# A change to a kernel

A Trainium2 kernel in raw Bass. Each change is traced through the code before it is run; then its result is given, and at the end why.

## The inputs

The reference program's inputs, by name, type and shape:

~~~text
x: float32 [16, 256, 32, 32]
L0_conv_Wp: float32 [768, 256]
L0_conv_bp: float32 [768]
L0_conv_Wo: float32 [256, 256]
L0_conv_bo: float32 [256]
L1_conv_norm_w: float32 [256]
L1_conv_norm_b: float32 [256]
L1_conv_qkv_w: float32 [768, 256]
L1_conv_proj_w: float32 [256, 256]
L1_conv_proj_b: float32 [256]
~~~

## The kernel

This version passes the check below. Parts that the changes do not touch are left out, as marked.

~~~python
import numpy as np
import concourse.bass as bass
import concourse.mybir as mybir
from contextlib import ExitStack
F32 = mybir.dt.float32
F32R = mybir.dt.float32r
ALU = mybir.AluOpType
ACT = mybir.ActivationFunctionType
AX = mybir.AxisListType
P = 128
B, C, HW = 16, 256, 32 * 32
HEADS, D = 4, 64
CC = C // P
JT = HW // P
HALF = 512
IT = HALF // P
GROUPS = 8
GSIZE = C // GROUPS
EPS = 1e-5
Q_SCALE = D ** -0.5
L1_SCALE = C ** -0.5
LEAD = 5
LAG = 2
POOL_NORM = (0,)
PRO, BODY, LAST = "prologue", "body", "last"
LOOPS = B - 1
def heads(*hs):
    return [("H", h, c) for h in hs for c in range(2)]
L1_UNITS = [("L", 0, 0), ("L", 0, 1)]
NEXT_TILES = [(("H", 2, 0), it) for it in range(IT)] + [(("H", 2, 1), 0)]
def tiles_of(units, gen):
    return [(u, it, gen) for u in units for it in range(IT)]
def make_slots(kind):
    if kind == PRO:
        lead_in, units, gap = 17, heads(0, 1), None
        fill = {0: "w0", 1: "w1", 2: "w2", 3: "w3", 4: "w4", 5: "w5",
                6: "Q0", 7: "K0", 8: "Va", 9: "Vb", 10: "Q1", 11: "K1"}
        do = {2: ["x0"], 4: ["x1"], 13: ["VS"]}
    elif kind == BODY:
        lead_in, units, gap = 0, heads(2, 3, 0, 1) + L1_UNITS, None
        fill = {5: "Q0", 6: "K0", 10: "Va", 11: "Vb", 12: "Q1", 13: "K1", 19: "W0", 20: "W1",
                22: "G1", 23: "G2", 25: "g0", 26: "g1", 28: "va", 29: "vb"}
        do = {0: ["x0"], 3: ["x1"], 8: ["O0"], 18: ["VS", "O1"], 21: ["s0"], 22: ["s1"],
              24: ["h0"], 25: ["h1"]}
    else:
        lead_in, units, gap = 0, heads(2, 3) + L1_UNITS, (16, 15)
        fill = {19: "W0", 20: "W1", 22: "G1", 23: "G2", 24: "g0", 25: "g1", 26: "va", 27: "vb"}
        do = {8: ["O0"], 18: ["O1"], 20: ["s0"], 21: ["s1"], 24: ["h0", "h1"]}
    real = tiles_of(units, 0)
    order = [None] * lead_in + real
    if gap:
        order = order[:gap[0]] + [None] * gap[1] + order[gap[0]:]
    following = [] if kind == LAST else [(u, it, 1) for u, it in NEXT_TILES]
    slots = []
    for s, t in enumerate(order):
        a = s + LEAD
        ahead = order[a] if a < len(order) else (following[a - len(order)] if a - len(order) < len(following) else None)
        slots.append(dict(tile=t, score=ahead, fill=fill.get(s), do=do.get(s, [])))
    return slots
SLOTS = {k: make_slots(k) for k in (PRO, BODY, LAST)}
def value_slots(slots, s):
    out = [s - LAG] if s >= LAG and slots[s - LAG]["tile"] else []
    if s == len(slots) - 1:
        out += [k for k in range(s - LAG + 1, s + 1) if slots[k]["tile"]]
    return out
def finished(slots, s):
    return [slots[k]["tile"][0] for k in value_slots(slots, s) if slots[k]["tile"][1] == IT - 1]
def ring_order(kind):
    out = []
    for sl in SLOTS[kind]:
        out += [sl["score"]] if sl["score"] else []
        out += [sl["fill"]] if sl["fill"] else []
    return out
def softmax_order(kind):
    out = [] if kind == PRO else [(*NEXT_TILES[-1], 0)]
    for sl in SLOTS[kind][:-1]:
        out += [sl["score"]] if sl["score"] else []
    return out
def per_slot(kind, of):
    return [x for s in range(len(SLOTS[kind])) for x in of(SLOTS[kind], s)]
def jts(slots, k):
    u, it, _ = slots[k]["tile"]
    return [(u, 2 * it), (u, 2 * it + 1)]
def order_of(pick):
    return {k: pick(k) for k in (PRO, BODY, LAST)}
def done_fills(kind, skip=()):
    return [sl["fill"] for sl in SLOTS[kind] if sl["fill"] and sl["fill"] not in skip]
def tasks(kind, names):
    return [d for sl in SLOTS[kind] for d in sl["do"] if d in names]
NO_HI = ("W0", "W1", "G1", "G2")
ORDER = {
    "ring_full": order_of(ring_order),
    "t_full": order_of(lambda k: per_slot(k, lambda sl, s: jts(sl, s) if sl[s]["tile"] else [])),
    "pv_done": order_of(lambda k: per_slot(k, lambda sl, s: [j for v in value_slots(sl, s) for j in jts(sl, v)])),
    "max_done": order_of(softmax_order),
    "exp_done": order_of(softmax_order),
    "rden_done": order_of(softmax_order),
    "norm_act": order_of(lambda k: [t for t in softmax_order(k) if t[1] not in POOL_NORM]),
    "norm_pool": order_of(lambda k: [t for t in softmax_order(k) if t[1] in POOL_NORM]),
    "hi_done": order_of(lambda k: done_fills(k, NO_HI)),
    "lo_done": order_of(done_fills),
    "acc_lower": order_of(lambda k: [u for u in per_slot(k, finished) if u[0] == "H"]),
    "acc_done": order_of(lambda k: per_slot(k, finished)),
    "split_hi": order_of(lambda k: tasks(k, ("x0", "x1", "VS", "O0", "O1", "h0", "h1"))),
    "split_lo": order_of(lambda k: tasks(k, ("x0", "x1", "O0", "O1", "h0", "h1"))),
    "v3_lo": order_of(lambda k: tasks(k, ("VS",))),
    "h_done": order_of(lambda k: tasks(k, ("h0", "h1"))),
    "stats_done": order_of(lambda k: tasks(k, ("s0", "s1"))),
    "dev_done": order_of(lambda k: ["dev"] if k != PRO else []),
    "rstd_done": order_of(lambda k: ["rstd"] if k != PRO else []),
}
assert len(ORDER["ring_full"][BODY]) % 2 == 0
class At:
    def __init__(self, kind, n):
        self.kind, self.n = kind, n
    def base(self, name):
        o = ORDER[name]
        if self.kind == PRO:
            return 0
        if self.kind == BODY:
            return self.n * len(o[BODY]) + len(o[PRO])
        return LOOPS * len(o[BODY]) + len(o[PRO])
    def back(self, name, key):
        before = [BODY] if self.kind == LAST else [PRO, BODY]
# ... lines 125 to 127 left out
    def of(self, name, key, previous=False):
        if previous:
            return self.base(name) - self.back(name, key)
        return self.base(name) + ORDER[name][self.kind].index(key) + 1
    def of_tile(self, name, tile):
        if tile in ORDER[name][self.kind]:
            return self.of(name, tile)
        return self.of(name, (tile[0], tile[1], 1), previous=True)
# ... lines 136 to 138 left out
def build_program(nc, x, Wp, bp, Wo, bo, norm_w, norm_b, qkv_w, proj_w, proj_b, out):
# ... lines 140 to 142 left out
    with ctx:
        def sb(name, shape, dt=F32):
            return ctx.enter_context(nc.sbuf_tensor(name, shape, dt))
        def sem(name):
            return ctx.enter_context(nc.semaphore(name))
        x_stage = sb("x_stage", [P, HW])
        resid = sb("resid", [P, CC, HW])
# ... lines 150 to 156 left out
        pt_hi = sb("pt_hi", [P, 4, HALF], F32R)
        pt_lo = sb("pt_lo", [P, 4, HALF], F32R)
        o_f = sb("o_f", [P, CC, HW])
# ... lines 160 to 171 left out
        bias0 = sb("bias0", [P, 3, CC])
        vecs = sb("vecs", [P, 4, CC])
# ... lines 174 to 195 left out
        ring = [ctx.enter_context(nc.psum_tensor(f"ring{i}", [P, HW], F32)) for i in range(2)]
        tbank = [ctx.enter_context(nc.psum_tensor(f"tbank{i}", [P, HALF], F32)) for i in range(2)]
        acc = [ctx.enter_context(nc.psum_tensor(f"acc{i}", [P, HALF], F32)) for i in range(2)]
        S = {name: sem(name) for name in ORDER}
        ring_full, t_full, pv_done = S["ring_full"], S["t_full"], S["pv_done"]
        max_done, exp_done, rden_done = S["max_done"], S["exp_done"], S["rden_done"]
        norm_act, norm_pool = S["norm_act"], S["norm_pool"]
        hi_done, lo_done, acc_lower, acc_done = S["hi_done"], S["lo_done"], S["acc_lower"], S["acc_done"]
        split_hi, split_lo, v3_lo, h_done = S["split_hi"], S["split_lo"], S["v3_lo"], S["h_done"]
        stats_done, dev_done, rstd_done = S["stats_done"], S["dev_done"], S["rstd_done"]
        thi_done, tlo_done = sem("thi_done"), sem("tlo_done")
# ... lines 207 to 211 left out
        CHAIN = 5
        block = ctx.enter_context(nc.Block())
        def buf(unit, it):
            return unit[2] * IT + it
        def image_passes(kind, n):
            return 0 if kind == PRO else n if kind == BODY else LOOPS
# ... lines 218 to 220 left out
        def projections(kind, n):
            return 1 if kind == PRO else n + 2
        def sp_part(sp, kind, n):
# ... lines 224 to 250 left out
            if kind == BODY:
                sp.wait_ge(split_lo, at.base("split_lo"))
                load_x(n + 1, 0)
            if kind != LAST:
                sp.wait_ge(split_lo, at.of("split_lo", "x0"))
                load_x(0 if kind == PRO else n + 1, 1)
                duplicate_k(0)
# ... lines 258 to 260 left out
            if kind != PRO:
                image = n if kind == BODY else B - 1
                for u in L1_UNITS:
                    sp.wait_ge(acc_done, at.of("acc_done", u))
                    cols = slice(u[2] * HALF, u[2] * HALF + HALF)
                    for cc in range(CC):
                        sp.dma_start(out_t[image, cc, :, cols], resid[:, cc, cols]).then_inc(stored, 16)
            if kind == LAST:
                sp.wait_ge(stored, B * 4 * 16)
            else:
                if kind == BODY:
                    sp.wait_ge(stored, (n + 1) * 4 * 16)
                for cc in range(CC):
                    sp.dma_start(resid[:, cc, :], x_t[0 if kind == PRO else n + 1, cc]).then_inc(resid_loaded, 16)
        def pe_part(pe, kind, n):
            at = At(kind, n)
# ... lines 277 to 283 left out
            def take_ring(key):
# ... lines 285 to 293 left out
                elif previous and old[:2] == NEXT_TILES[-1]:
                    pe.wait_ge(exp_done, at.of("exp_done", (*old[:2], 0)))
                else:
                    pe.wait_ge(exp_done, at.of("exp_done", old, previous))
                return ring[at.ring_buffer(key)]
            def scores(tile):
                (layer, h, c), it, gen = tile
                dst = take_ring(tile)
                q = slice((c * IT + it) * P, (c * IT + it + 1) * P)
                if layer == "H":
                    if c == 0 and it == 0 and h % 2 == 0:
                        pe.wait_ge(lo_done, at.of("lo_done", f"K{h // 2}"))
                        pe.wait_ge(k_dup[h // 2], projections(kind, n) * 4 * 16)
                    for j in range(2):
                        keys = slice(j * HALF, (j + 1) * HALF)
                        last = products(dst[:, keys], [(q_st[:, h, q], k_hh[:, h, keys]),
                                                       (q_st[:, h, q], k_ll[:, h, keys])])
                else:
                    if c == 0 and it == 0:
                        pe.wait_ge(lo_done, at.of("lo_done", "g1"))
                    for j in range(2):
                        keys = slice(j * HALF, (j + 1) * HALF)
                        last = products(dst[:, keys], [
                            (l[:, cc, q], r[:, cc, keys]) for cc in range(CC)
                            for l, r in ((og_hi, chan_hi), (og_hi, chan_lo), (og_lo, chan_hi))])
                last.then_inc(ring_full, 1)
# ... lines 320 to 326 left out
            def by_token(dst, half, w_hi, w_lo):
# ... lines 328 to 332 left out
                return last
            def filler(name):
                dst = take_ring(name)
                if name in ("w0", "w1"):
                    if name == "w0":
                        pe.wait_ge(w_loaded, 15 * 16)
                        pe.wait_ge(const_made, 5)
                    cc = int(name[1])
                    for t in range(6):
                        last = nc.tensor.transpose(dst[:, t * P:(t + 1) * P], raw_wp[:, t, cc * P:(cc + 1) * P], ident[:, :])
                elif name in ("w2", "w3"):
                    raw = raw_wo if name == "w2" else raw_pj
                    for cc in range(CC):
                        for a in range(2):
                            last = nc.tensor.transpose(dst[:, cc * C + a * P:cc * C + (a + 1) * P],
                                                       raw[:, a, cc * P:(cc + 1) * P], ident[:, :])
                elif name == "w4":
                    for m in range(CC):
                        last = products(dst[:, m * C:(m + 1) * C], [
                            (raw_l1[:, a, m * P:(m + 1) * P], raw_l1[:, 2 + a, :]) for a in range(2)])
                elif name == "w5":
                    pe.wait_ge(lo_done, at.of("lo_done", "w3"))
                    for m in range(CC):
                        last = products(dst[:, m * C:(m + 1) * C], [
                            (raw_l1[:, 4 + a, m * P:(m + 1) * P], pj_t[:, a, :]) for a in range(2)])
                elif name[0] in "QK":
                    t, pair = "QK".index(name[0]), int(name[1])
                    pe.wait_ge(split_hi, at.of("split_hi", "x1"))
                    pe.wait_ge(split_lo, at.of("split_lo", "x1"))
                    cols = slice(pair * P, (pair + 1) * P)
                    last = by_channel(dst, [wp_hi[:, cc, t, cols] for cc in range(CC)],
                                      [wp_lo[:, cc, t, cols] for cc in range(CC)], chan_hi, chan_lo)
                elif name[0] == "V":
                    last = by_token(dst, "ab".index(name[1]), [wp_hi[:, cc, 2, :] for cc in range(CC)],
                                    [wp_lo[:, cc, 2, :] for cc in range(CC)])
                elif name[0] == "W":
                    pe.wait_ge(split_hi, at.of("split_hi", "O1"))
                    pe.wait_ge(split_lo, at.of("split_lo", "O1"))
                    cols = slice(int(name[1]) * P, (int(name[1]) + 1) * P)
                    last = by_channel(dst, [wo_hi[:, cc, cols] for cc in range(CC)],
                                      [wo_lo[:, cc, cols] for cc in range(CC)], og_hi, og_lo)
                elif name == "G1":
                    pe.wait_ge(stats_done, at.of("stats_done", "s1"))
                    last = products(dst[:, 0:CC], [(gmean[:, :], mv[:, :, 0])])
                elif name == "G2":
                    pe.wait_ge(dev_done, at.of("dev_done", "dev"))
                    last = products(dst[:, 0:CC], [(gmean[:, :], spread[:, :])])
                elif name[0] == "g":
                    pe.wait_ge(split_hi, at.of("split_hi", "h1"))
                    pe.wait_ge(split_lo, at.of("split_lo", "h1"))
                    cols = slice(int(name[1]) * P, (int(name[1]) + 1) * P)
                    last = by_channel(dst, [a_hi[:, cc, cols] for cc in range(CC)],
                                      [a_lo[:, cc, cols] for cc in range(CC)], chan_hi, chan_lo)
                else:
                    last = by_token(dst, "ab".index(name[1]), [b_hi[:, cc, :] for cc in range(CC)],
                                    [b_lo[:, cc, :] for cc in range(CC)])
                last.then_inc(ring_full, 1)
            def transposes(s):
                u, it, _ = slots[s]["tile"]
                if it == 0:
                    pe.wait_ge(norm_act, at.of_tile("norm_act", (u, IT - 1, 0)))
                    pe.wait_ge(norm_pool, at.of_tile("norm_pool", (u, max(POOL_NORM), 0)))
                for u, jt in jts(slots, s):
                    i = ORDER["t_full"][kind].index((u, jt))
                    if i >= 2 or kind != PRO:
                        pe.wait_ge(tlo_done, at.base("t_full") + i - 1)
                    for q in range(IT):
                        last = nc.tensor.transpose(tbank[jt % 2][:, q * P:(q + 1) * P],
                                                   probs[:, buf(u, q), jt * P:(jt + 1) * P], ident[:, :])
                    last.then_inc(t_full, 1)
            def values(s):
                order = ORDER["acc_done"][kind]
                for u, jt in jts(slots, s):
                    i = ORDER["t_full"][kind].index((u, jt))
                    first, final = jt == 0, jt == JT - 1
                    if first:
                        k = order.index(u)
                        if u[0] == "L":
                            pe.wait_ge(acc_done, at.base("acc_done") + k)
                        elif kind != PRO and k < 2:
                            pe.wait_ge(acc_done, at.base("acc_done"))
                        elif k >= 2:
                            pe.wait_ge(acc_done, at.base("acc_done") + k - 1)
                        if u == ("H", 0, 0):
                            pe.wait_ge(lo_done, at.of("lo_done", "Vb"))
                        if u == ("H", 3, 0):
                            pe.wait_ge(v3_lo, at.base("v3_lo"))
                        if u == ("L", 0, 0):
                            pe.wait_ge(lo_done, at.of("lo_done", "vb"))
                    pe.wait_ge(thi_done, at.base("t_full") + i + 1)
                    hi, lo = pt_hi[:, jt % 4, :], pt_lo[:, jt % 4, :]
                    if u[0] == "H":
                        v = v_st[:, u[1], jt, :]
                        nc.tensor.matmul(acc[u[2]][:, :], v, hi, start=first, stop=False)
                        pe.wait_ge(tlo_done, at.base("t_full") + i + 1)
                        last = nc.tensor.matmul(acc[u[2]][:, :], v, lo, start=False, stop=final)
                    else:
                        for m in range(CC):
                            o = slice(m * P, (m + 1) * P)
                            products(acc[m][:, :], [(v1_hi[:, jt, o], hi), (v1_lo[:, jt, o], hi)],
                                     start=first, stop=False)
                        pe.wait_ge(tlo_done, at.base("t_full") + i + 1)
                        for m in range(CC):
                            o = slice(m * P, (m + 1) * P)
                            last = products(acc[m][:, :], [(v1_hi[:, jt, o], lo)], start=False, stop=final)
                    last.then_inc(pv_done, 1)
            for s, sl in enumerate(slots):
                todo = value_slots(slots, s)
                if todo[:1] == [s - LAG]:
                    values(s - LAG)
                if sl["tile"]:
                    transposes(s)
                rest = [v for v in todo if v != s - LAG]
                for v in rest[:-1]:
                    values(v)
                if sl["score"]:
                    scores(sl["score"])
                if sl["fill"]:
                    filler(sl["fill"])
                for v in rest[-1:]:
                    values(v)
        def act_part(act, kind, n):
            at = At(kind, n)
            slots = SLOTS[kind]
            def upper(dst, src, **kw):
                return nc.scalar.activation(dst, src, ACT.Identity, **kw)
            def exponent(tile):
                u, it, _ = tile
                act.wait_ge(max_done, at.of("max_done", tile))
                free_probs(act, at, tile)
                b = buf(u, it)
                nc.scalar.activation(probs[:, b, :], ring[ring_of(at, tile)][:, :], ACT.Exp, bias=negmax[:, b:b + 1],
                                     accum_out=den[:, b:b + 1]).then_inc(exp_done, 1)
            def normalise(tile):
                b = buf(*tile[:2])
                act.wait_ge(rden_done, at.of("rden_done", tile))
                nc.scalar.activation(probs[:, b, :], probs[:, b, :], ACT.Copy,
                                     scale=rden[:, b:b + 1]).then_inc(norm_act, 1)
            def fill_hi(name):
                src = ring[at.ring_buffer(name)]
                act.wait_ge(ring_full, at.of("ring_full", name))
                if name in ("w0", "w1"):
                    cc = int(name[1])
                    upper(wp_hi[:, cc, 0, :], src[:, 0:C], scale=Q_SCALE)
                    last = upper(wp_hi[:, cc, 1:3, :], src[:, C:3 * C].rearrange("p (t c) -> p t c", t=2))
                elif name == "w2":
                    last = upper(wo_hi[:, :, :], src[:, 0:2 * C].rearrange("p (t c) -> p t c", t=2))
                elif name == "w3":
                    last = upper(pj_t, src[:, 0:2 * C].rearrange("p (t c) -> p t c", t=2))
                elif name == "w4":
                    last = upper(a_hi[:, :, :], src[:, 0:2 * C].rearrange("p (t c) -> p t c", t=2), scale=L1_SCALE)
                elif name == "w5":
                    last = upper(b_hi[:, :, :], src[:, 0:2 * C].rearrange("p (t c) -> p t c", t=2))
                elif name[0] in "QK":
                    t, pair = "QK".index(name[0]), int(name[1])
                    dst = (q_st, k_hh)[t]
                    if kind == PRO:
                        if name == "Q0":
                            act.wait_ge(bias_scaled, 1)
                    else:
                        if pair == 0:
                            act.wait_ge(ring_full, at.base("ring_full") - ring_back(at, (("H", 1, 1), IT - 1, 0)))
                        else:
                            act.wait_ge(ring_full, at.of("ring_full", (("H", 3, 1), IT - 1, 0)))
                        if t == 1:
                            act.wait_ge(k_dup[pair], (projections(kind, n) - 1) * 4 * 16)
                    for hh in range(2):
                        rows = slice(D * hh, D * hh + D)
                        last = upper(dst[rows, 2 * pair + hh, :], src[rows, :], bias=bias0[rows, t, pair:pair + 1])
                elif name[0] == "V":
                    half = "ab".index(name[1])
                    if kind != PRO:
                        act.wait_ge(pv_done, at.of("pv_done", (("H", 2, 1), JT - 1)))
                    jt = slice(half * JT // 2, (half + 1) * JT // 2)
                    view = src[:, :].rearrange("p (j h d) -> p j h d", h=HEADS, d=D)
                    for h in range(HEADS - 1):
                        upper(v_st[:, h, jt, 0:D], view[:, :, h, :])
                    stage = x_stage[:, 0:JT * D].rearrange("p (j d) -> p j d", d=D)
                    if name == "Va":
                        act.wait_ge(split_lo, at.of("split_lo", "x1"))
                    last = nc.scalar.activation(stage[:, jt, :], view[:, :, HEADS - 1, :], ACT.Identity)
                elif name[0] == "g":
                    last = upper(og_hi[:, int(name[1]), :], src[:, :])
                else:
                    half = "ab".index(name[1])
                    last = upper(v1_hi[:, half * JT // 2:(half + 1) * JT // 2, :],
                                 src[:, :].rearrange("p (j c) -> p j c", c=C))
                last.then_inc(hi_done, 1)
            def task(name):
                if name in ("x0", "x1"):
                    cc = int(name[1])
                    if kind == BODY and cc == 0:
                        act.wait_ge(ring_full, at.base("ring_full") - ring_back(at, (("L", 0, 1), IT - 1, 0)))
                    act.wait_ge(x_loaded, x_loads(kind, n, cc))
                    upper(chan_hi[:, cc, :], x_stage[:, :]).then_inc(split_hi, 1)
                elif name == "VS":
                    if kind == BODY:
                        act.wait_ge(pv_done, at.of("pv_done", (("H", 3, 1), JT - 1)))
                    act.wait_ge(hi_done, at.of("hi_done", "Vb"))
                    upper(v_st[:, HEADS - 1, :, 0:D],
                          x_stage[:, 0:JT * D].rearrange("p (j d) -> p j d", d=D)).then_inc(split_hi, 1)
                elif name in ("O0", "O1"):
                    pair = int(name[1])
                    if pair == 0:
                        act.wait_ge(acc_done, at.base("acc_done") - acc_back(at, ("H", 1, 1)))
                    else:
                        act.wait_ge(acc_done, at.of("acc_done", ("H", 3, 1)))
                    if pair == 0 and kind != PRO:
                        act.wait_ge(ring_full, at.base("ring_full"))
                    upper(og_hi[:, pair, :], o_f[:, pair, :]).then_inc(split_hi, 1)
                elif name in ("h0", "h1"):
                    cc = int(name[1])
                    act.wait_ge(h_done, at.of("h_done", name))
                    if kind == BODY and cc == 0:
                        act.wait_ge(ring_full, at.of("ring_full", "K1"))
                    upper(chan_hi[:, cc, :], x_stage[:, :]).then_inc(split_hi, 1)
            if kind == PRO:
                act.wait_ge(vec_loaded, 10 * 16)
                nc.scalar.activation(bias0[:, 0, :], bias0[:, 0, :], ACT.Copy, scale=Q_SCALE).then_inc(bias_scaled, 1)
            for s, sl in enumerate(slots):
                tile = softmax_tile(kind, s)
                if tile:
                    exponent(tile)
                if sl["tile"]:
                    for u, jt in jts(slots, s):
                        i = ORDER["t_full"][kind].index((u, jt))
                        act.wait_ge(t_full, at.base("t_full") + i + 1)
                        if i >= 4 or kind != PRO:
                            act.wait_ge(pv_done, at.base("t_full") + i + 1 - 4)
                        upper(pt_hi[:, jt % 4, :], tbank[jt % 2][:, :]).then_inc(thi_done, 1)
                for u in finished(slots, s):
                    if u[0] == "H":
                        _, h, c = u
                        act.wait_ge(pv_done, at.of("pv_done", (u, JT - 1)))
                        if h == 0 and kind == BODY:
                            act.wait_ge(split_lo, at.of("split_lo", "O0"))
                        if h == 2 and c == 0:
                            act.wait_ge(split_lo, at.base("split_lo"))
                        nc.scalar.activation(o_f[D * (h % 2):D * (h % 2) + D, h // 2, c * HALF:(c + 1) * HALF],
                                             acc[c][D:2 * D, :], ACT.Identity).then_inc(acc_lower, 1)
                if tile and tile[1] not in POOL_NORM:
                    normalise(tile)
                if s > 0 and slots[s - 1]["fill"] and slots[s - 1]["fill"] not in NO_HI:
                    fill_hi(slots[s - 1]["fill"])
                for name in sl["do"]:
                    task(name)
        def dve_part(dve, kind, n):
            at = At(kind, n)
            slots = SLOTS[kind]
            links = [0]
            def link(instruction):
                links[0] += 1
                instruction.then_inc(chain, 1)
                dve.wait_ge(chain, image_passes(kind, n) * CHAIN + links[0])
            def lower(dst, src, hi, scale=None, bias=None):
                if scale is None and bias is None:
                    return nc.vector.tensor_tensor(dst, src, hi.bitcast(F32), ALU.subtract)
                if bias is None:
                    return nc.vector.scalar_tensor_tensor(dst, src, scale, hi.bitcast(F32), ALU.mult, ALU.subtract)
                return nc.vector.scalar_tensor_tensor(dst, src, bias, hi.bitcast(F32), ALU.add, ALU.subtract)
            def fill_lo(name):
                src = ring[at.ring_buffer(name)]
                if name in NO_HI:
                    dve.wait_ge(ring_full, at.of("ring_full", name))
                else:
                    dve.wait_ge(hi_done, at.of("hi_done", name))
                if name in ("w0", "w1"):
                    cc = int(name[1])
                    lower(wp_lo[:, cc, 0, :], src[:, 0:C], wp_hi[:, cc, 0, :], scale=Q_SCALE)
                    last = lower(wp_lo[:, cc, 1:3, :], src[:, C:3 * C].rearrange("p (t c) -> p t c", t=2),
                                 wp_hi[:, cc, 1:3, :])
                elif name == "w2":
                    last = lower(wo_lo[:, :, :], src[:, 0:2 * C].rearrange("p (t c) -> p t c", t=2), wo_hi[:, :, :])
                elif name == "w3":
                    last = nc.vector.memset(mhalf[:, :], -0.5)
                elif name == "w4":
                    last = lower(a_lo[:, :, :], src[:, 0:2 * C].rearrange("p (t c) -> p t c", t=2), a_hi[:, :, :],
                                 scale=L1_SCALE)
                elif name == "w5":
                    last = lower(b_lo[:, :, :], src[:, 0:2 * C].rearrange("p (t c) -> p t c", t=2), b_hi[:, :, :])
                elif name[0] == "Q":
                    pair = int(name[1])
                    for hh in range(2):
                        rows, other = slice(D * hh, D * hh + D), slice(D - D * hh, 2 * D - D * hh)
                        h = 2 * pair + hh
                        last = lower(q_st[other, h, :], src[rows, :], q_st[rows, h, :], bias=bias0[rows, 0, pair:pair + 1])
                elif name[0] == "K":
                    pair = int(name[1])
                    for hh in range(2):
                        rows, h = slice(D * hh, D * hh + D), 2 * pair + hh
                        last = lower(k_ll[rows, h, :], src[rows, :], k_hh[rows, h, :], bias=bias0[rows, 1, pair:pair + 1])
                elif name[0] == "V":
                    half = "ab".index(name[1])
                    jt = slice(half * JT // 2, (half + 1) * JT // 2)
                    view = src[:, :].rearrange("p (j h d) -> p j h d", h=HEADS, d=D)
                    for h in range(HEADS - 1):
                        last = lower(v_st[:, h, jt, D:2 * D], view[:, :, h, :], v_st[:, h, jt, 0:D])
                elif name[0] == "W":
                    m = int(name[1])
                    dve.wait_ge(resid_loaded, (image_passes(kind, n) + 1) * CC * 16)
                    last = nc.vector.scalar_tensor_tensor(resid[:, m, :], src[:, :], vecs[:, 0, m:m + 1],
                                                          resid[:, m, :], ALU.add, ALU.add)
                elif name == "G1":
                    last = nc.vector.tensor_copy(gm[:, :], src[:, 0:CC])
                elif name == "G2":
                    last = nc.vector.tensor_scalar(varp[:, :], src[:, 0:CC], EPS, None, ALU.add)
                elif name[0] == "g":
                    last = lower(og_lo[:, int(name[1]), :], src[:, :], og_hi[:, int(name[1]), :])
                else:
                    half = "ab".index(name[1])
                    jt = slice(half * JT // 2, (half + 1) * JT // 2)
                    last = lower(v1_lo[:, jt, :], src[:, :].rearrange("p (j c) -> p j c", c=C), v1_hi[:, jt, :])
                last.then_inc(lo_done, 1)
                if name == "G1":
                    dve.wait_ge(lo_done, at.of("lo_done", "G1"))
                    link(nc.vector.tensor_tensor(dev[:, :], mv[:, :, 0], gm[:, :], ALU.subtract))
                    link(nc.vector.tensor_tensor(dev2[:, :], dev[:, :], dev[:, :], ALU.mult))
                    nc.vector.tensor_tensor(spread[:, :], dev2[:, :], mv[:, :, 1], ALU.add).then_inc(dev_done, 1)
            def task(name):
                if name == "VS":
                    dve.wait_ge(split_hi, at.of("split_hi", "VS"))
                    stage = x_stage[:, 0:JT * D].rearrange("p (j d) -> p j d", d=D)
                    lower(v_st[:, HEADS - 1, :, D:2 * D], stage, v_st[:, HEADS - 1, :, 0:D]).then_inc(v3_lo, 1)
                elif name in ("s0", "s1"):
                    m = int(name[1])
                    dve.wait_ge(lo_done, at.of("lo_done", f"W{m}"))
                    nc.vector.bn_stats(bst[:, m, 0, :], resid[:, m, 0:HALF])
                    nc.vector.bn_stats(bst[:, m, 1, :], resid[:, m, HALF:HW])
                    dve.drain()
                    nc.vector.bn_aggr(mv[:, m, :], bst[:, m, :, :].rearrange("p a b -> p (a b)")).then_inc(stats_done, 1)
                elif name in ("h0", "h1"):
                    cc = int(name[1])
                    if cc == 0:
                        dve.wait_ge(rstd_done, at.of("rstd_done", "rstd"))
                        link(nc.vector.tensor_tensor(ga[:, :], rstd[:, :], vecs[:, 1, :], ALU.mult))
                        link(nc.vector.tensor_tensor(gam[:, :], gm[:, :], ga[:, :], ALU.mult))
                        link(nc.vector.tensor_tensor(gb[:, :], vecs[:, 2, :], gam[:, :], ALU.subtract))
                    else:
                        dve.wait_ge(split_lo, at.of("split_lo", "h0"))
                    nc.vector.tensor_scalar(x_stage[:, :], resid[:, cc, :], ga[:, cc:cc + 1], gb[:, cc:cc + 1],
                                            ALU.mult, ALU.add).then_inc(h_done, 1)
            if kind == PRO:
                dve.wait_ge(vec_loaded, 10 * 16)
            for s, sl in enumerate(slots):
                tile = softmax_tile(kind, s)
                if tile:
                    b = buf(*tile[:2])
                    dve.wait_ge(ring_full, ring_value(at, tile))
                    nc.vector.tensor_reduce(negmax[:, b:b + 1], ring[ring_of(at, tile)][:, :], axis=AX.X, op=ALU.max,
                                            negate=True).then_inc(max_done, 1)
                    dve.wait_ge(exp_done, at.of("exp_done", tile))
                    nc.vector.reciprocal(rden[:, b:b + 1], den[:, b:b + 1]).then_inc(rden_done, 1)
                if sl["tile"]:
                    for u, jt in jts(slots, s):
                        i = ORDER["t_full"][kind].index((u, jt))
                        dve.wait_ge(thi_done, at.base("t_full") + i + 1)
                        lower(pt_lo[:, jt % 4, :], tbank[jt % 2][:, :], pt_hi[:, jt % 4, :]).then_inc(tlo_done, 1)
                for u in finished(slots, s):
                    layer, h, c = u
                    cols = slice(c * HALF, (c + 1) * HALF)
                    if layer == "H":
                        dve.wait_ge(acc_lower, at.of("acc_lower", u))
                        rows = slice(D * (h % 2), D * (h % 2) + D)
                        o = o_f[rows, h // 2, cols]
                        nc.vector.scalar_tensor_tensor(o, acc[c][0:D, :], bias0[rows, 2, h // 2:h // 2 + 1], o,
                                                       ALU.add, ALU.add).then_inc(acc_done, 1)
                    else:
                        dve.wait_ge(pv_done, at.of("pv_done", (u, JT - 1)))
                        for m in range(CC):
                            last = nc.vector.scalar_tensor_tensor(resid[:, m, cols], acc[m][:, :], vecs[:, 3, m:m + 1],
                                                                  resid[:, m, cols], ALU.add, ALU.add)
                        last.then_inc(acc_done, 1)
                if s > 0 and slots[s - 1]["fill"]:
                    fill_lo(slots[s - 1]["fill"])
                for name in sl["do"]:
                    task(name)
        def pool_part(pool, kind, n):
            at = At(kind, n)
            slots = SLOTS[kind]
            if kind == PRO:
                pool.memset(ident[:, :], 0.0).then_inc(const_made, 1)
                pool.memset(gmean[:, :], 1.0 / GSIZE).then_inc(const_made, 1)
                pool.wait_ge(const_made, 2)
                pool.affine_select(out=ident[:, :], in_=ident[:, :], compare_op=ALU.not_equal, fill=1.0, base=0,
                                   pattern=[[-1, P]], channel_multiplier=1).then_inc(const_made, 1)
                g = gmean[:, :].rearrange("p (g c) -> p g c", c=GSIZE)
                pool.affine_select(out=g, in_=g, compare_op=ALU.is_ge, fill=0.0, base=0,
                                   pattern=[[-GSIZE, P // GSIZE], [0, GSIZE]], channel_multiplier=1).then_inc(const_made, 1)
                pool.wait_ge(const_made, 4)
                pool.affine_select(out=g, in_=g, compare_op=ALU.is_ge, fill=0.0, base=GSIZE - 1,
                                   pattern=[[GSIZE, P // GSIZE], [0, GSIZE]], channel_multiplier=-1).then_inc(const_made, 1)
            for s, sl in enumerate(slots):
                tile = softmax_tile(kind, s)
                if tile and tile[1] in POOL_NORM:
                    b = buf(*tile[:2])
                    pool.wait_ge(rden_done, at.of("rden_done", tile))
                    pool.tensor_tensor(probs[:, b, :], probs[:, b, :], rden[:, b:b + 1].to_broadcast([P, HW]), ALU.mult).then_inc(norm_pool, 1)
                if s > 0 and slots[s - 1]["fill"] == "G2":
                    pool.wait_ge(lo_done, at.of("lo_done", "G2"))
                    pool.tensor_tensor(rstd[:, :], varp[:, :], mhalf[:, :], ALU.pow).then_inc(rstd_done, 1)
                for name in sl["do"]:
                    if name[0] in "xOh":
                        cc = int(name[1])
                        hi, lo, src = ((og_hi, og_lo, o_f[:, cc, :]) if name[0] == "O" else
                                       (chan_hi, chan_lo, x_stage[:, :]))
                        pool.wait_ge(split_hi, at.of("split_hi", name))
                        pool.tensor_tensor(lo[:, cc, :], src, hi[:, cc, :].bitcast(F32), ALU.subtract).then_inc(split_lo, 1)
        def softmax_tile(kind, s):
            if s == 0:
                return None if kind == PRO else (*NEXT_TILES[-1], 0)
            return SLOTS[kind][s - 1]["score"]
        def ring_back(at, key):
            before = [BODY] if at.kind == LAST else [PRO, BODY]
            found = {len(ORDER["ring_full"][k]) - ORDER["ring_full"][k].index(key) - 1
                     for k in before if key in ORDER["ring_full"][k]}
            return min(found)
        def acc_back(at, unit):
            before = [BODY] if at.kind == LAST else [PRO, BODY]
            return min(len(ORDER["acc_done"][k]) - ORDER["acc_done"][k].index(unit) - 1 for k in before)
        def ring_value(at, tile):
            if tile in ORDER["ring_full"][at.kind]:
                return at.of("ring_full", tile)
            return at.of("ring_full", (tile[0], tile[1], 1), previous=True)
        def ring_of(at, tile):
            if tile in ORDER["ring_full"][at.kind]:
                return at.ring_buffer(tile)
            first = 0 if at.kind == PRO else len(ORDER["ring_full"][PRO])
            return (first - 1 - at.back("ring_full", (tile[0], tile[1], 1))) % 2
        def free_probs(act, at, tile):
            done = ORDER["t_full"][at.kind]
            u, it, gen = tile
            if gen == 1:
                units = [t[0] for t in (sl["tile"] for sl in SLOTS[at.kind]) if t and t[1] == 0]
                old = units[-2] if u[2] == 0 else units[-1]
                act.wait_ge(t_full, at.of("t_full", (old, JT - 1)))
                return
            units = [t[0] for t in (sl["tile"] for sl in SLOTS[at.kind]) if t and t[1] == 0]
            k = units.index(u) - 2
            if k >= 0:
                act.wait_ge(t_full, at.of("t_full", (units[k], JT - 1)))
            elif at.kind != PRO:
                act.wait_ge(t_full, at.base("t_full") + (k + 1) * JT)
        def whole(engine, part):
            part(engine, PRO, 0)
# ... lines 777 to 780 left out
        def _(sp):
            whole(sp, sp_part)
# ... lines 783 to 788 left out
        @block.vector
        def _(dve):
            whole(dve, dve_part)
        @block.tensor
        def _(pe):
            whole(pe, pe_part)
_INS = ['x', 'L0_conv_Wp', 'L0_conv_bp', 'L0_conv_Wo', 'L0_conv_bo', 'L1_conv_norm_w', 'L1_conv_norm_b',
        'L1_conv_qkv_w', 'L1_conv_proj_w', 'L1_conv_proj_b']
_OUTS = [((B, C, 32, 32), 'float32')]
def kernel(**inputs):
# ... lines 799 to 804 left out
    for name in _INS:
        a = _np.ascontiguousarray(inputs[name])
        arrays[f"in_{name}_dram"] = a
        args.append(nc.dram_tensor(f"in_{name}_dram", a.shape, _mybir.dt.from_np(a.dtype), kind="ExternalInput").ap())
    for i, (shape, dtype) in enumerate(_OUTS):
        dt = _mybir.dt.from_np(_np.dtype(dtype))
        args.append(nc.dram_tensor(f"out_{i}_dram", shape, dt, kind="ExternalOutput").ap())
# ... lines 812 to 816 left out
~~~

## The check

Each version is built for the chip and then run in the instruction-level simulator with its race detector on. The run must end, and the outputs must be finite and agree with the reference within bounds. A version can fail by a data race, a semaphore race, a deadlock, NaN or inf, wrong values, a read of memory that it has not written, or a refusal by the build. The simulator fills memory that was never written with NaN and refuses most reads of bytes that still belong to an earlier tile.

## Change 1, to the kernel above

~~~diff
--- before.py
+++ after.py
@@ -19,33 +19,33 @@
 EPS = 1e-5
 Q_SCALE = D ** -0.5
 L1_SCALE = C ** -0.5
-LEAD = 5
+LEAD = 6
 LAG = 2
-POOL_NORM = (0,)
+POOL_NORM = (0, 1, 2)
 PRO, BODY, LAST = "prologue", "body", "last"
 LOOPS = B - 1
 def heads(*hs):
     return [("H", h, c) for h in hs for c in range(2)]
 L1_UNITS = [("L", 0, 0), ("L", 0, 1)]
-NEXT_TILES = [(("H", 2, 0), it) for it in range(IT)] + [(("H", 2, 1), 0)]
+NEXT_TILES = [(("H", 2, i // IT), i % IT) for i in range(LEAD)]
 def tiles_of(units, gen):
     return [(u, it, gen) for u in units for it in range(IT)]
 def make_slots(kind):
     if kind == PRO:
-        lead_in, units, gap = 17, heads(0, 1), None
+        lead_in, units, gap = 12 + LEAD, heads(0, 1), None
         fill = {0: "w0", 1: "w1", 2: "w2", 3: "w3", 4: "w4", 5: "w5",
                 6: "Q0", 7: "K0", 8: "Va", 9: "Vb", 10: "Q1", 11: "K1"}
         do = {2: ["x0"], 4: ["x1"], 13: ["VS"]}
     elif kind == BODY:
         lead_in, units, gap = 0, heads(2, 3, 0, 1) + L1_UNITS, None
         fill = {5: "Q0", 6: "K0", 10: "Va", 11: "Vb", 12: "Q1", 13: "K1", 19: "W0", 20: "W1",
-                22: "G1", 23: "G2", 25: "g0", 26: "g1", 28: "va", 29: "vb"}
-        do = {0: ["x0"], 3: ["x1"], 8: ["O0"], 18: ["VS", "O1"], 21: ["s0"], 22: ["s1"],
-              24: ["h0"], 25: ["h1"]}
+                21: "G1", 22: "G2", 25: "g0", 26: "g1", 28: "va", 29: "vb"}
+        do = {0: ["x0"], 3: ["x1"], 8: ["O0"], 17: ["O1", "VS"], 19: ["s0"], 20: ["s1"],
+              22: ["h0"], 23: ["h1"]}
     else:
         lead_in, units, gap = 0, heads(2, 3) + L1_UNITS, (16, 15)
-        fill = {19: "W0", 20: "W1", 22: "G1", 23: "G2", 24: "g0", 25: "g1", 26: "va", 27: "vb"}
-        do = {8: ["O0"], 18: ["O1"], 20: ["s0"], 21: ["s1"], 24: ["h0", "h1"]}
+        fill = {18: "W0", 19: "W1", 20: "G1", 21: "G2", 22: "g0", 23: "g1", 24: "va", 26: "vb"}
+        do = {8: ["O0"], 17: ["O1"], 18: ["s0"], 19: ["s1"], 21: ["h0", "h1"]}
     real = tiles_of(units, 0)
     order = [None] * lead_in + real
     if gap:
@@ -68,14 +68,21 @@
 def ring_order(kind):
     out = []
     for sl in SLOTS[kind]:
-        out += [sl["score"]] if sl["score"] else []
         out += [sl["fill"]] if sl["fill"] else []
-    return out
-def softmax_order(kind):
-    out = [] if kind == PRO else [(*NEXT_TILES[-1], 0)]
-    for sl in SLOTS[kind][:-1]:
         out += [sl["score"]] if sl["score"] else []
     return out
+def softmax_tile(kind, s):
+    if s == 0:
+        return None if kind == PRO else (*NEXT_TILES[-1], 0)
+    return SLOTS[kind][s - 1]["score"]
+def norm_tile(kind, s):
+    if s == 0:
+        return None if kind == PRO else (*NEXT_TILES[-2], 0)
+    return softmax_tile(kind, s - 1)
+def softmax_order(kind):
+    return [t for t in (softmax_tile(kind, s) for s in range(len(SLOTS[kind]))) if t]
+def norm_order(kind):
+    return [t for t in (norm_tile(kind, s) for s in range(len(SLOTS[kind]))) if t]
 def per_slot(kind, of):
     return [x for s in range(len(SLOTS[kind])) for x in of(SLOTS[kind], s)]
 def jts(slots, k):
@@ -94,9 +101,9 @@
     "pv_done": order_of(lambda k: per_slot(k, lambda sl, s: [j for v in value_slots(sl, s) for j in jts(sl, v)])),
     "max_done": order_of(softmax_order),
     "exp_done": order_of(softmax_order),
-    "rden_done": order_of(softmax_order),
-    "norm_act": order_of(lambda k: [t for t in softmax_order(k) if t[1] not in POOL_NORM]),
-    "norm_pool": order_of(lambda k: [t for t in softmax_order(k) if t[1] in POOL_NORM]),
+    "rden_done": order_of(norm_order),
+    "norm_act": order_of(lambda k: [t for t in norm_order(k) if t[1] not in POOL_NORM]),
+    "norm_pool": order_of(lambda k: [t for t in norm_order(k) if t[1] in POOL_NORM]),
     "hi_done": order_of(lambda k: done_fills(k, NO_HI)),
     "lo_done": order_of(done_fills),
     "acc_lower": order_of(lambda k: [u for u in per_slot(k, finished) if u[0] == "H"]),
@@ -445,10 +452,10 @@
                 rest = [v for v in todo if v != s - LAG]
                 for v in rest[:-1]:
                     values(v)
+                if sl["fill"]:
+                    filler(sl["fill"])
                 if sl["score"]:
                     scores(sl["score"])
-                if sl["fill"]:
-                    filler(sl["fill"])
                 for v in rest[-1:]:
                     values(v)
         def act_part(act, kind, n):
@@ -546,13 +553,25 @@
                     if kind == BODY and cc == 0:
                         act.wait_ge(ring_full, at.of("ring_full", "K1"))
                     upper(chan_hi[:, cc, :], x_stage[:, :]).then_inc(split_hi, 1)
+            def take_lower(u):
+                layer, h, c = u
+                if layer == "L":
+                    return
+                act.wait_ge(pv_done, at.of("pv_done", (u, JT - 1)))
+                if h == 0 and kind == BODY:
+                    act.wait_ge(split_lo, at.of("split_lo", "O0"))
+                if h == 2 and c == 0:
+                    act.wait_ge(split_lo, at.base("split_lo"))
+                nc.scalar.activation(o_f[D * (h % 2):D * (h % 2) + D, h // 2, c * HALF:(c + 1) * HALF],
+                                     acc[c][D:2 * D, :], ACT.Identity).then_inc(acc_lower, 1)
             if kind == PRO:
                 act.wait_ge(vec_loaded, 10 * 16)
                 nc.scalar.activation(bias0[:, 0, :], bias0[:, 0, :], ACT.Copy, scale=Q_SCALE).then_inc(bias_scaled, 1)
             for s, sl in enumerate(slots):
-                tile = softmax_tile(kind, s)
-                if tile:
-                    exponent(tile)
+                done = finished(slots, s)
+                last_slot = s == len(slots) - 1
+                for u in [] if last_slot else done:
+                    take_lower(u)
                 if sl["tile"]:
                     for u, jt in jts(slots, s):
                         i = ORDER["t_full"][kind].index((u, jt))
@@ -560,20 +579,16 @@
                         if i >= 4 or kind != PRO:
                             act.wait_ge(pv_done, at.base("t_full") + i + 1 - 4)
                         upper(pt_hi[:, jt % 4, :], tbank[jt % 2][:, :]).then_inc(thi_done, 1)
-                for u in finished(slots, s):
-                    if u[0] == "H":
-                        _, h, c = u
-                        act.wait_ge(pv_done, at.of("pv_done", (u, JT - 1)))
-                        if h == 0 and kind == BODY:
-                            act.wait_ge(split_lo, at.of("split_lo", "O0"))
-                        if h == 2 and c == 0:
-                            act.wait_ge(split_lo, at.base("split_lo"))
-                        nc.scalar.activation(o_f[D * (h % 2):D * (h % 2) + D, h // 2, c * HALF:(c + 1) * HALF],
-                                             acc[c][D:2 * D, :], ACT.Identity).then_inc(acc_lower, 1)
+                for u in done if last_slot else []:
+                    take_lower(u)
+                tile = norm_tile(kind, s)
                 if tile and tile[1] not in POOL_NORM:
                     normalise(tile)
-                if s > 0 and slots[s - 1]["fill"] and slots[s - 1]["fill"] not in NO_HI:
-                    fill_hi(slots[s - 1]["fill"])
+                tile = softmax_tile(kind, s)
+                if tile:
+                    exponent(tile)
+                if sl["fill"] and sl["fill"] not in NO_HI:
+                    fill_hi(sl["fill"])
                 for name in sl["do"]:
                     task(name)
         def dve_part(dve, kind, n):
@@ -671,6 +686,21 @@
                         dve.wait_ge(split_lo, at.of("split_lo", "h0"))
                     nc.vector.tensor_scalar(x_stage[:, :], resid[:, cc, :], ga[:, cc:cc + 1], gb[:, cc:cc + 1],
                                             ALU.mult, ALU.add).then_inc(h_done, 1)
+            def take_result(u):
+                layer, h, c = u
+                cols = slice(c * HALF, (c + 1) * HALF)
+                if layer == "H":
+                    dve.wait_ge(acc_lower, at.of("acc_lower", u))
+                    rows = slice(D * (h % 2), D * (h % 2) + D)
+                    o = o_f[rows, h // 2, cols]
+                    nc.vector.scalar_tensor_tensor(o, acc[c][0:D, :], bias0[rows, 2, h // 2:h // 2 + 1], o,
+                                                   ALU.add, ALU.add).then_inc(acc_done, 1)
+                else:
+                    dve.wait_ge(pv_done, at.of("pv_done", (u, JT - 1)))
+                    for m in range(CC):
+                        last = nc.vector.scalar_tensor_tensor(resid[:, m, cols], acc[m][:, :], vecs[:, 3, m:m + 1],
+                                                              resid[:, m, cols], ALU.add, ALU.add)
+                    last.then_inc(acc_done, 1)
             if kind == PRO:
                 dve.wait_ge(vec_loaded, 10 * 16)
             for s, sl in enumerate(slots):
@@ -680,30 +710,25 @@
                     dve.wait_ge(ring_full, ring_value(at, tile))
                     nc.vector.tensor_reduce(negmax[:, b:b + 1], ring[ring_of(at, tile)][:, :], axis=AX.X, op=ALU.max,
                                             negate=True).then_inc(max_done, 1)
-                    dve.wait_ge(exp_done, at.of("exp_done", tile))
+                tile = norm_tile(kind, s)
+                if tile:
+                    b = buf(*tile[:2])
+                    dve.wait_ge(exp_done, at.of_tile("exp_done", tile))
                     nc.vector.reciprocal(rden[:, b:b + 1], den[:, b:b + 1]).then_inc(rden_done, 1)
+                done = finished(slots, s)
+                urgent = s + 1 < len(slots) and any(
+                    slots[v]["tile"][0][0] == "L" for v in value_slots(slots, s + 1))
+                for u in done if urgent else []:
+                    take_result(u)
                 if sl["tile"]:
                     for u, jt in jts(slots, s):
                         i = ORDER["t_full"][kind].index((u, jt))
                         dve.wait_ge(thi_done, at.base("t_full") + i + 1)
                         lower(pt_lo[:, jt % 4, :], tbank[jt % 2][:, :], pt_hi[:, jt % 4, :]).then_inc(tlo_done, 1)
-                for u in finished(slots, s):
-                    layer, h, c = u
-                    cols = slice(c * HALF, (c + 1) * HALF)
-                    if layer == "H":
-                        dve.wait_ge(acc_lower, at.of("acc_lower", u))
-                        rows = slice(D * (h % 2), D * (h % 2) + D)
-                        o = o_f[rows, h // 2, cols]
-                        nc.vector.scalar_tensor_tensor(o, acc[c][0:D, :], bias0[rows, 2, h // 2:h // 2 + 1], o,
-                                                       ALU.add, ALU.add).then_inc(acc_done, 1)
-                    else:
-                        dve.wait_ge(pv_done, at.of("pv_done", (u, JT - 1)))
-                        for m in range(CC):
-                            last = nc.vector.scalar_tensor_tensor(resid[:, m, cols], acc[m][:, :], vecs[:, 3, m:m + 1],
-                                                                  resid[:, m, cols], ALU.add, ALU.add)
-                        last.then_inc(acc_done, 1)
-                if s > 0 and slots[s - 1]["fill"]:
-                    fill_lo(slots[s - 1]["fill"])
+                for u in [] if urgent else done:
+                    take_result(u)
+                if sl["fill"]:
+                    fill_lo(sl["fill"])
                 for name in sl["do"]:
                     task(name)
         def pool_part(pool, kind, n):
@@ -722,12 +747,12 @@
                 pool.affine_select(out=g, in_=g, compare_op=ALU.is_ge, fill=0.0, base=GSIZE - 1,
                                    pattern=[[GSIZE, P // GSIZE], [0, GSIZE]], channel_multiplier=-1).then_inc(const_made, 1)
             for s, sl in enumerate(slots):
-                tile = softmax_tile(kind, s)
+                tile = norm_tile(kind, s)
                 if tile and tile[1] in POOL_NORM:
                     b = buf(*tile[:2])
                     pool.wait_ge(rden_done, at.of("rden_done", tile))
                     pool.tensor_tensor(probs[:, b, :], probs[:, b, :], rden[:, b:b + 1].to_broadcast([P, HW]), ALU.mult).then_inc(norm_pool, 1)
-                if s > 0 and slots[s - 1]["fill"] == "G2":
+                if sl["fill"] == "G2":
                     pool.wait_ge(lo_done, at.of("lo_done", "G2"))
                     pool.tensor_tensor(rstd[:, :], varp[:, :], mhalf[:, :], ALU.pow).then_inc(rstd_done, 1)
                 for name in sl["do"]:
@@ -737,10 +762,6 @@
                                        (chan_hi, chan_lo, x_stage[:, :]))
                         pool.wait_ge(split_hi, at.of("split_hi", name))
                         pool.tensor_tensor(lo[:, cc, :], src, hi[:, cc, :].bitcast(F32), ALU.subtract).then_inc(split_lo, 1)
-        def softmax_tile(kind, s):
-            if s == 0:
-                return None if kind == PRO else (*NEXT_TILES[-1], 0)
-            return SLOTS[kind][s - 1]["score"]
         def ring_back(at, key):
             before = [BODY] if at.kind == LAST else [PRO, BODY]
             found = {len(ORDER["ring_full"][k]) - ORDER["ring_full"][k].index(key) - 1
~~~

### Trace

**Step 1. Inventory, in diff order.**
- `LEAD` 6, `POOL_NORM = (0, 1, 2)`: scores run six slots ahead, and Pool normalises three of every four tiles of `probs`.
- `NEXT_TILES` now ends with `(("H",2,1),1)`. `lead_in` is 18, and the `fill` and `do` tables shift.
- `ring_order`: the fill precedes the score. PE order matches.
- New module functions `softmax_tile`, `norm_tile`, `norm_order`; `rden_done`, `norm_act`, `norm_pool` follow `norm_order`.
- ACT per slot: `take_lower`, `pt_hi`, `normalise`, `exponent`, `fill_hi` of this slot, tasks. On the last slot `take_lower` follows `pt_hi`.
- DVE per slot: reduce, reciprocal of the older tile, `take_result` if urgent, `pt_lo`, else `take_result`, `fill_lo`, tasks.
- Pool: `norm_tile`, pow in G2's own slot. The nested `softmax_tile` is removed.

**Step 2. Lengths and counts.** PRO has 18 + 16 = 34 slots, BODY 40, LAST 16 + 15 + 8 = 39. BODY scores fill all 40 slots (34 own, six of gen 1 at slots 34 to 39) and there are 14 fills: 54 entries, even, so the assert holds. PRO has 12 fills and scores at slots 12 to 33, 34 entries.

**Step 3. Do keys survive the part boundary?** BODY slot 0 has softmax `(H2,1),1,0` and norm `(H2,1),0,0`. The reciprocal uses `at.of_tile("exp_done", tile)`; the gen 0 key is absent from BODY's exp order (which begins with it 1), so it falls to the gen 1 key, the last exponent of PRO or BODY. `ring_value` does likewise for it 1, the last ring entry. PE slot 0 transposes `(H2,0)` and needs norm of it 3, scored at slot 37 and normalised at 39, the last `norm_act` entry in both parts; it 2 is the last `norm_pool` entry. Keys agree. The body of `back` is left out, but both preceding parts end alike.

**Step 4. Is a unit normalised before its transposes?** For a unit starting at s0, it 3 is scored at s0-3, exponentiated at s0-2, normalised at s0-1. ACT's `normalise` waits `rden_done`, which DVE posts early in s0-1 after the exponent of s0-2. PE waits `norm_act` for it 3 and `norm_pool` for `max(POOL_NORM)` = 2. Every it is covered.

**Step 5. Are eight `probs` buffers enough?** Tile (u,0) is exponentiated at s0-5, exactly the last transpose slot of unit u-2 (s0-8 to s0-5). On ACT the exponent now follows the `t_full` waits, and `free_probs` waits on that same count. H3,0: exponent at slot 3, H2,0 transposed through slot 3. Gen 1: exponent at slot 35 waits on (L,0,0), slots 32 to 35; at 39 on (L,0,1); the boundary tile in slot 0 waits for `base`. PRO: slot 29 against H1,0 in 26 to 29. No PE transpose waits for that exponent. The moved exponent is what makes this legal.

**Step 6. `den`, `rden`, `negmax`.** Reuse comes eight tiles later. The new exponent waits for old transposes, which waited for both normalisers, which waited for the old reciprocal. The DVE reduce runs after DVE has waited for far newer exponents. Pool reads `probs` after `rden_done`, itself after `exp_done`. Ordered by semaphores, not queue position.

**Step 7. Can ring reuse form a cycle?** In slot s the score takes the buffer of score s-1 when a fill is present; its exponent is in ACT slot s, before `fill_hi(s)`, and its max is DVE's first act. With fills in s-1 and s and a score in s-1, fill s needs `lo_done` of fill s-1. Tightest is BODY slot 26: PE fills `g1`, then scores (L,0,0), waiting `lo_done` of `g1`. ACT 26 does exponent of score 25, then `fill_hi(g1)`; DVE does `fill_lo(g1)`. Neither needs score 26. PRO and BODY part ends: score 39 needs the exponent from slot 38; next slot 0 needs that from 39; slot 1 needs the boundary tile, the visible `NEXT_TILES[-1]` branch. The rest of `take_ring` is left out.

**Step 8. PV and transposed buffers.** ACT's `pt_hi` in slot s waits for j index i-4, which PE does first in slot s. PE's values need slot s-2's `tlo_done`. The `pv_done` wait of `take_lower` before `pt_hi` is only for values that precede transposes. In PRO slot 33, values(33) come last and need `thi_done` of slot 33; the `last_slot` branch puts `pt_hi` first. Score 33 before them needs the exponent of slot 32. No cycle.

**Step 9. Urgent results.** BODY slot 33: (H1,1) finishes from values(31). DVE waits `acc_lower`, given at the start of ACT 33, needing only slot 31's halves. Slot 37: (L,0,0) needs values(35), with slot 35's halves done. PE then meets the L `acc_done` wait at 38. Slot 39 is not urgent, so `pt_lo` precedes the take. LAST: L finishes at 36 and 38 similarly.

**Step 10. Norm chain.** BODY 17: ACT takes H3,1's lower half, later `O1` waits `acc_done`; DVE 17 supplies it before its own `VS`. The ACT order O1, VS matches `split_hi`, derived from `do`. W0 19 with s0, W1 20 with s1, G1 21, G2 22 with pow, then h0: DVE issues G2's `fill_lo` before waiting `rstd_done`. Pool's slot 22 norm needs only DVE's earlier reciprocal. LAST 18, 19, 20, 21 repeats this; h1 waits `split_lo` of h0. Five links per image remain.

**Step 11. Overwrites with early fills.** Va at 10 waits (H2,1)'s values, PE slot 9. VS at 17 waits (H3,1)'s, PE slot 17. Q1 at 12 waits the H3,1 score of slot 9. `x0` waits ring `base` minus 6, which includes the L score at slot 33. Q0's wait takes the smaller distance, 6, valid in both parts. h0 waits K1's ring entry, after both V fills. g0's overwrite of `og_hi` waits `ring_full` of g0, after W1. H0 scores start at 10, K0 is filled at 6, with `k_dup` waited.

**Step 12. `x_stage`.** DVE's h0 follows its wait for ACT's VS read and its own VS. The next image's load waits `split_lo` base, after h1. Whether the first BODY load waits for PRO's VS lies in left-out parts of `sp_part`; K1 at 11 and VS at 13 there are unmoved.

**Step 13. Legality and banks.** Pool's product touches only SBUF (`probs`, `rden`), as the Trainium skill's PSUM page requires of GpSimd. ACT and DVE stay apart on `acc`, `tbank` and the ring through `acc_lower`, `thi_done`, `hi_done` and `max_done`, satisfying that page's bank × quadrant rule. No allocation grows.

**Step 14. Weighing.** No fault followed. The riskiest access is the exponent's write to `probs` with the longer lead, closed by `free_probs` together with the exponent placed after the `t_full` waits. The next is the slot 26 score after `g1`, closed by filler before scores. Residual risk lies in left-out lines of `take_ring` and `sp_part`. The forecast is a pass.

Verdict before the run: it passes the check (chance of passing: 88 in 100).

### Result

The version passed the check.

## Why change 1 passed

A near version deadlocked:

~~~text
DeadlockException: Deadlock detected!
simulate(): machine quiescent with 18 timeline(s) still parked — deadlock:
  Core 0: ACT waits for PE, PE waits for ACT.
  The program has branches, so an instruction said to be still to come may never run.
  Core 0: ACT is stuck at I-625 (Activation, kernel.py:568): pv_done (Sem102) is 30 and must be >= 32. PE I-3456 (Matmult, kernel.py:435) would add 1, but c
~~~

From that version to this one:

~~~diff
--- before.py
+++ after.py
@@ -554,18 +554,23 @@
                         act.wait_ge(ring_full, at.of("ring_full", "K1"))
                     upper(chan_hi[:, cc, :], x_stage[:, :]).then_inc(split_hi, 1)
+            def take_lower(u):
+                layer, h, c = u
+                if layer == "L":
+                    return
+                act.wait_ge(pv_done, at.of("pv_done", (u, JT - 1)))
+                if h == 0 and kind == BODY:
+                    act.wait_ge(split_lo, at.of("split_lo", "O0"))
+                if h == 2 and c == 0:
+                    act.wait_ge(split_lo, at.base("split_lo"))
+                nc.scalar.activation(o_f[D * (h % 2):D * (h % 2) + D, h // 2, c * HALF:(c + 1) * HALF],
+                                     acc[c][D:2 * D, :], ACT.Identity).then_inc(acc_lower, 1)
             if kind == PRO:
                 act.wait_ge(vec_loaded, 10 * 16)
                 nc.scalar.activation(bias0[:, 0, :], bias0[:, 0, :], ACT.Copy, scale=Q_SCALE).then_inc(bias_scaled, 1)
             for s, sl in enumerate(slots):
-                for u in finished(slots, s):
-                    if u[0] == "H":
-                        _, h, c = u
-                        act.wait_ge(pv_done, at.of("pv_done", (u, JT - 1)))
-                        if h == 0 and kind == BODY:
-                            act.wait_ge(split_lo, at.of("split_lo", "O0"))
-                        if h == 2 and c == 0:
-                            act.wait_ge(split_lo, at.base("split_lo"))
-                        nc.scalar.activation(o_f[D * (h % 2):D * (h % 2) + D, h // 2, c * HALF:(c + 1) * HALF],
-                                             acc[c][D:2 * D, :], ACT.Identity).then_inc(acc_lower, 1)
+                done = finished(slots, s)
+                last_slot = s == len(slots) - 1
+                for u in [] if last_slot else done:
+                    take_lower(u)
                 if sl["tile"]:
                     for u, jt in jts(slots, s):
@@ -575,4 +580,6 @@
                             act.wait_ge(pv_done, at.base("t_full") + i + 1 - 4)
                         upper(pt_hi[:, jt % 4, :], tbank[jt % 2][:, :]).then_inc(thi_done, 1)
+                for u in done if last_slot else []:
+                    take_lower(u)
                 tile = norm_tile(kind, s)
                 if tile and tile[1] not in POOL_NORM:
~~~

The tight place is the prologue's last slot, 33. There `value_slots` returns 31, 32 and 33, so `finished` reports ("H",1,1). Its `take_lower` waits for `pv_done` 32, because the prologue has 4 units of 8 values each. PE runs `values(31)`, transposes, `values(32)`, the score, then `values(33)`. `values(33)` waits on `thi_done`, which ACT's `pt_hi` copies of the same slot provide.

The near version ran the same code, written inline, before `pt_hi` in every slot. After `values(32)`, 15 tiles of 2 give `pv_done` 30. ACT wants 32 and PE wants slot 33's `thi_done`. This matches "pv_done (Sem102) is 30 and must be >= 32" and "ACT waits for PE, PE waits for ACT". The message is cut before naming PE's wait, so `thi_done` is read from the code.

`for u in done if last_slot else []:` after the copies removes the cycle. In other slots a finished unit comes only from `values(s - LAG)`, which PE issues before its transposes, so the early take is safe. The deciding rule comes from the code: each engine's stream meets its waits in order, and a wait may not precede the same engine's increment that it depends on.

On a chip. No chip run of this version is shown, and a pass in the simulator leaves that open.

The trace in hindsight. The forecast was right. Step 8 decided it: "the `last_slot` branch puts `pt_hi` first" names the slot, the value order and the semaphore of the near deadlock.

Step 5 is false in "The moved exponent is what makes this legal". The last transpose of slot s waits only for `tlo_done` through slot s-1, and `values(s - LAG)` needs slot s-2's halves, so an exponent before slot s's `pt_hi` closes no cycle there. The wait in `free_probs` is enough to order the write, wherever in the slot the exponent stands. Step 14 repeats this in its ranking.

Step 3 (`back`), step 7 (`take_ring`) and step 12 (`sp_part`) rested partly on left-out lines. The pass settles those doubts for this simulator run only.

To carry over. When a consumer's wait is moved ahead of the copies that feed the producer, check the last slot of each part separately, where the drain makes the awaited values depend on that same slot's copies.
